# A change to a kernel

A Trainium2 kernel in Tile. Each change is traced through the code before it is run; then its result is given, and at the end why.

## The kernel

This version passes the check below. Parts that the changes do not touch are left out, as marked.

~~~python
from contextlib import ExitStack
import concourse.bass as bass
import concourse.tile as tile
from concourse import mybir
from concourse.bass import ds
from concourse.masks import make_identity
from concourse._compat import with_exitstack
F32 = mybir.dt.float32
BF16 = mybir.dt.bfloat16
I32 = mybir.dt.int32
AF = mybir.ActivationFunctionType
ALU = mybir.AluOpType
AX = mybir.AxisListType
PSUM = bass.MemoryType.PSUM
DRAM = bass.MemoryType.DRAM
P = 128
J = 17
BIG = 1.0e30
LN_EPS = 1e-5
SB = 4
NC = 4
BINS = P // NC
CH = 4
def bins_of_degrees(lam):
    return max(0, int(lam - 3.0 * lam ** 0.5))
def slots_of_blocks(n, lam, blocks):
# ... lines 27 to 33 left out
    out = [[] for _ in range(blocks)]
    for k in range(len(tail) - 1):
        d = k + 1
        mean = n * tail[d]
        if mean < 5e-4 and k > 0:
            break
        d = 0 if d <= low else min(d, low + BINS - 1)
        mean = n * tail[d]
        most = mean + 4.0 * math.sqrt(mean) + 1.0
        for b in range(blocks):
            count = min(P, math.ceil(most) - b * P) if k else P
            if count > 0:
                out[b].append(P)
# ... lines 47 to 69 left out
):
    nc = tc.nc
    N, D = out.shape
    NP = x.shape[0]
    NT = NP // P
    EC = src.shape[1]
    NCH = EC // J
    L, TY, _, _ = Wk.shape
    _, H, RT, HS, _ = Watt.shape
    HP = H // 2
    TG = RT // 16
    TC = TY // NC
    CB = -(-int(N / NC + 2.5 * (N / NC) ** 0.5) // P)
    NB = NC * CB
    NR = NB * P
    LOW = bins_of_degrees(P * EC / N)
    CT = slots_of_blocks(N / NC, P * EC / N, CB) * NC
    KB = [len(c) for c in CT]
    KO = [sum(KB[:b]) for b in range(NB)]
    KS = sum(KB)
    PAD = P * EC + P
    assert D == P and H * HS == D and H == 8 and HS == 16 and EC % J == 0 and NP > N and L == 2
    assert max(KB) * H + P <= 512 and max(KB) <= P and min(KB) >= CH and NR >= NP and NB <= P and TY == NC * TC
    keep = ctx.enter_context(tc.tile_pool(name="keep", bufs=1))
    wts = ctx.enter_context(tc.tile_pool(name="wts", bufs=1))
    dram = ctx.enter_context(tc.tile_pool(name="dram", bufs=1, space=DRAM))
    tabs = [dram.tile([NP * RT, 2 * D], F32, name=f"tab{l}") for l in range(L)]
    kvs = dram.tile([PAD, 1], I32, name="kvs")
    typed = dram.tile([NB, P], I32, name="typed")
    xrd = dram.tile([NR, D], F32, name="xrd")
    hrd = dram.tile([NR, D], F32, name="hrd")
    qrd = [dram.tile([NR, D], F32, name=f"qrd{l}") for l in range(L)]
    ident = keep.tile([P, P], F32, name="ident")
    make_identity(nc, ident)
    ell = keep.tile([P, KS], I32, name="ell")
    neg = keep.tile([P, KS], F32, name="neg")
    degr = keep.tile([P, NB], F32, name="degr")
    nonempty = keep.tile([P, NB], F32, name="nonempty")
    start = keep.tile([P, NB], I32, name="start")
    node = keep.tile([P, NB], I32, name="node")
    row2 = keep.tile([P, TG, NB], I32, name="row2")
    alpha = keep.tile([P, L, NB], F32, name="alpha")
    beta = keep.tile([P, L, NB], F32, name="beta")
    over = keep.tile([1, 1], I32, name="over")
    deepest = keep.tile([1, 1], I32, name="deepest")
    wkqv = wts.tile([P, 3, TY, D], F32, name="wkqv")
    wq0 = wts.tile([P, TY, D], F32, name="wq0")
    wa = wts.tile([P, TY, D], F32, name="wa")
    bdk = wts.tile([P, RT, 2 * HS], F32, name="bdk")
    bdv = wts.tile([P, RT, 2 * HS], F32, name="bdv")
    prit = wts.tile([P, RT], F32, name="prit")
    gt = wts.tile([P, L, D], F32, name="gt")
    bt = wts.tile([P, L, D], F32, name="bt")
    ffw = wts.tile([P, D], F32, name="ffw")
    ffb = wts.tile([1, D], F32, name="ffb")
    one_row = wts.tile([1, P], F32, name="one_row")
    def load_typed(to, w):
        nc.scalar.dma_start(to, w.rearrange("t d o -> d t o"))
    def load_edge_weights(l):
        nc.vector.memset(bdk, 0.0)
        nc.vector.memset(bdv, 0.0)
        for h in range(H):
            s = slice(h * HS, (h + 1) * HS)
            c = slice((h % 2) * HS, (h % 2 + 1) * HS)
            nc.scalar.dma_start(bdk[s, :, c], Watt[l, h].rearrange("t d o -> d t o"))
            nc.scalar.dma_start(bdv[s, :, c], Wmsg[l, h].rearrange("t d o -> d t o"))
            nc.scalar.dma_start(prit[s, :], pri[l, h:h + 1, :].to_broadcast([HS, RT]))
    def scale_edge_weights():
        nc.vector.tensor_scalar(prit, prit, 1.0 / float(HS) ** 0.5, None, op0=ALU.mult)
        nc.vector.tensor_tensor(bdk, bdk, prit.unsqueeze(2).to_broadcast([P, RT, 2 * HS]),
                                op=ALU.mult)
# ... lines 141 to 152 left out
    def superblocks(n):
        k = -(-n // SB)
        for c in range(k):
            yield n * c // k, n * (c + 1) // k - n * c // k
    def rows(ap, i0, k):
        return ap[i0 * P:(i0 + k) * P, :].rearrange("(i p) d -> p i d", p=P)
    def masked(pool, types, ntb, hT, n):
        for t in types:
            xm = pool.tile([P, SB * P], F32, name="xm", bufs=TC)
            nc.vector.scalar_tensor_tensor(xm[:, :n], ntb[:, :n], float(t), hT[:, :n],
                                           op0=ALU.is_equal, op1=ALU.mult)
            yield t, xm
    def typed_linear(pool, types, ntb, hT, n, outs):
        types = list(types)
        for t, xm in masked(pool, types, ntb, hT, n):
            for ps, w in outs:
                nc.tensor.matmul(ps[:, :n], w[:, t, :], xm[:, :n],
                                 start=(t == types[0]), stop=(t == types[-1]))
    def transposed(nps, src_of, k):
        tr = nps.tile([P, SB * P], F32, name="nb")
        for i in range(k):
            nc.tensor.transpose(tr[:, i * P:(i + 1) * P], src_of(i), ident)
        return tr
    def table_block(pool, ps_pool, kT, vT, i, share, bufs, store):
        for tg in range(TG):
            tt = slice(tg * 16, (tg + 1) * 16)
            st = pool.tile([P, 16, 2 * D], F32, name="st", bufs=bufs)
            for half, (yT, bd) in enumerate(((kT, bdk), (vT, bdv))):
                for hp in range(HP):
                    s = slice(hp * 2 * HS, (hp + 1) * 2 * HS)
                    pt = ps_pool.tile([P, SB * P], F32, name="nb").rearrange(
# ... lines 184 to 188 left out
                    if hp in share:
                        nc.vector.tensor_copy(to, pt)
                    else:
                        nc.scalar.copy(to, pt)
                yield
            store(tg, st)
    prep = ctx.enter_context(ExitStack())
    pp = prep.enter_context(tc.tile_pool(name="prep", bufs=1))
    pp2 = prep.enter_context(tc.tile_pool(name="prep2", bufs=2))
    pps = prep.enter_context(tc.tile_pool(name="prep_ps", bufs=1, space=PSUM))
    dsti = pp.tile([P, EC], I32, name="dsti")
    srci = pp.tile([P, EC], I32, name="srci")
    eti = pp.tile([P, EC], I32, name="eti")
    kvi = pp.tile([P, EC], I32, name="kvi")
    nxt = pp.tile([P, 1], I32, name="nxt")
    nti = pp.tile([P, NT], I32, name="nti")
    nc.sync.dma_start(dsti, dst[0:P])
    nc.sync.dma_start(nxt, dst[1:P + 1, 0:1])
    nc.sync.dma_start(srci, src)
    nc.sync.dma_start(eti, etype)
    nc.sync.dma_start(nti, ntype.rearrange("(i p) -> p i", p=P))
    coli = pp.tile([P, P], I32, name="coli")
    nc.gpsimd.iota(coli, pattern=[[1, P]], base=0, channel_multiplier=0)
    rowi = pp.tile([P, 1], I32, name="rowi")
    nc.gpsimd.iota(rowi, pattern=[[0, 1]], base=0, channel_multiplier=1)
    nodef = pp.tile([P, NT], F32, name="nodef")
    nc.gpsimd.iota(nodef, pattern=[[P, NT]], base=0, channel_multiplier=1,
                   allow_small_or_imprecise_dtypes=True)
    colf = pp.tile([P, P], F32, name="colf")
    nc.vector.tensor_copy(colf, coli)
    rowf = pp.tile([P, 1], F32, name="rowf")
    nc.vector.tensor_copy(rowf, rowi)
    ones = pp.tile([P, P], F32, name="ones")
    nc.vector.memset(ones, 1.0)
    colb = pp.tile([P, P], BF16, name="colb")
    nc.vector.tensor_copy(colb, colf)
    below = pp.tile([P, P], F32, name="below")
    nc.vector.tensor_scalar(below, colf, rowf, None, op0=ALU.is_lt)
    above = pp.tile([P, P], F32, name="above")
    nc.vector.tensor_scalar(above, colf, rowf, None, op0=ALU.is_gt)
    nc.vector.scalar_tensor_tensor(kvi, srci, float(RT), eti, op0=ALU.mult, op1=ALU.add)
    falls = pp.tile([P, EC], F32, name="falls", tag="lo")
    nc.vector.tensor_tensor(falls[:, :EC - 1], dsti[:, :EC - 1], dsti[:, 1:], op=ALU.is_gt)
    nc.vector.tensor_tensor(falls[:, EC - 1:], dsti[:, EC - 1:], nxt, op=ALU.is_gt)
    nfalls = pp.tile([P, 1], F32, name="nfalls")
    nc.vector.tensor_reduce(nfalls, falls, axis=AX.X, op=ALU.add)
    nf_ps = pps.tile([1, 1], F32, name="ps")
    nc.tensor.matmul(nf_ps, nfalls, ones[:, 0:1], start=True, stop=True)
    nfi = pp.tile([1, 1], I32, name="nfi")
    nc.vector.tensor_copy(nfi, nf_ps)
    def degrees(got):
        loi = pp.tile([P, EC], I32, name="loi", tag="lo")
        hii = pp.tile([P, EC], I32, name="hii")
        lob = pp.tile([P, EC], BF16, name="lob")
        hib = pp.tile([P, EC], BF16, name="hib")
# ... lines 244 to 247 left out
        deg_ps = pps.tile([P, NT], F32, name="ps")
        for c in range(NCH):
            cols = slice(c * J, (c + 1) * J)
            ol = pp2.tile([P, J, P], BF16, name="ol")
            oh = pp2.tile([P, J, NT], BF16, name="oh")
# ... lines 253 to 257 left out
            for j in range(J):
                nc.tensor.matmul(deg_ps, ol[:, j, :], oh[:, j, :],
                                 start=(c == 0 and j == 0), stop=(c == NCH - 1 and j == J - 1))
            yield
        yield
        deg = pp.tile([P, NT], F32, name="deg")
        nc.vector.tensor_copy(deg, deg_ps)
        tot_ps = pps.tile([P, NT], F32, name="ps")
        nc.tensor.matmul(tot_ps, ones, deg, start=True, stop=True)
        tot = pp.tile([P, NT], F32, name="tot")
        yield
        nc.vector.tensor_copy(tot, tot_ps)
        pre_ps = pps.tile([P, NT], F32, name="ps")
        nc.tensor.matmul(pre_ps, above, deg, start=True, stop=True)
        ptr = pp.tile([P, NT], F32, name="ptr")
# ... lines 273 to 275 left out
        nc.vector.tensor_tensor(ptr, ptr, pre_ps, op=ALU.add)
        got.append((deg, ptr))
        yield
    unsorted = nc.values_load(nfi[0:1, 0:1], min_val=0, max_val=P * EC)
    cnt = dram.tile([NP + P, 1], I32, name="cnt")
    order = dram.tile([P * EC, 2], I32, name="order")
    with tc.If(unsorted > 0):
        found = []
        for _ in degrees(found):
            pass
        ptr = found[0][1]
        ptri = pp.tile([P, NT], I32, name="ptri")
        nc.vector.tensor_copy(ptri, ptr)
        nc.sync.dma_start(cnt[:NP, 0].rearrange("(i p) -> p i", p=P), ptri)
        with tc.For_i(0, EC, 1) as j:
            pair = pp.tile([P, 2], I32, name="pair")
            nc.vector.tensor_copy(pair[:, 0:1], dsti[:, ds(j, 1)])
            nc.vector.tensor_copy(pair[:, 1:2], kvi[:, ds(j, 1)])
            df = pp.tile([P, 1], F32, name="df")
            nc.vector.tensor_copy(df, pair[:, 0:1])
            c0 = pp.tile([P, 1], I32, name="c0")
# ... lines 297 to 299 left out
            dr_ps = pps.tile([P, P], F32, name="ps")
            nc.tensor.transpose(dr_ps, df.to_broadcast([P, P]), ident)
            same = pp.tile([P, P], F32, name="same")
            nc.vector.tensor_scalar(same, dr_ps, df, None, op0=ALU.is_equal)
            prior = pp.tile([P, P], F32, name="prior")
            nc.vector.tensor_tensor(prior, same, below, op=ALU.mult)
            n_same = pp.tile([P, 1], F32, name="n_same")
            nc.vector.tensor_reduce(n_same, same, axis=AX.X, op=ALU.add)
            n_prior = pp.tile([P, 1], F32, name="n_prior")
            nc.vector.tensor_reduce(n_prior, prior, axis=AX.X, op=ALU.add)
            c0f = pp.tile([P, 1], F32, name="c0f")
            nc.vector.tensor_copy(c0f, c0)
            pos = pp.tile([P, 1], I32, name="pos")
            nc.vector.tensor_tensor(pos, n_prior, c0f, op=ALU.add)
            c1 = pp.tile([P, 1], I32, name="c1")
            nc.vector.tensor_tensor(c1, n_same, c0f, op=ALU.add)
            last = pp.tile([P, 1], F32, name="last")
            nc.vector.tensor_scalar(last, n_prior, 1.0, n_same, op0=ALU.add, op1=ALU.is_equal)
            spare = pp.tile([P, 1], F32, name="spare")
# ... lines 319 to 321 left out
            to = pp.tile([P, 1], I32, name="to")
# ... lines 323 to 329 left out
        both = pp.tile([P, EC, 2], I32, name="both")
# ... lines 331 to 334 left out
    zrow = pp.tile([P, 1], I32, name="zrow")
    nc.vector.memset(zrow, 0)
    nc.sync.dma_start(kvs[P * EC:, :], zrow)
    zeros = pp.tile([P, 2 * D], F32, name="zeros")
    nc.vector.memset(zeros, 0.0)
    for r in range(N * RT, NP * RT, P):
        n = min(P, NP * RT - r)
        nc.sync.dma_start(tabs[1][r:r + n, :], zeros[:n])
    with tc.tile_pool(name="tp", bufs=2) as tp, \
            tc.tile_pool(name="tlin", bufs=1, space=PSUM) as tlin, \
            tc.tile_pool(name="tnb", bufs=5, space=PSUM) as tnb:
        def rank_order():
            found = []
            yield from degrees(found)
            deg, ptr = found[0]
            real = pp.tile([P, NT], F32, name="real")
            nc.vector.tensor_scalar(real, nodef, float(N), None, op0=ALU.is_lt)
            nc.vector.tensor_tensor(deg, deg, real, op=ALU.mult)
            clsi = pp.tile([P, NT], I32, name="clsi")
            nc.vector.tensor_single_scalar(clsi, nti, TC.bit_length() - 1,
                                           op=ALU.arith_shift_right)
            key = pp.tile([P, NT], F32, name="key")
            nc.vector.tensor_scalar(key, deg, float(LOW), 0.0, op0=ALU.subtract, op1=ALU.max)
            nc.vector.tensor_scalar(key, key, float(BINS - 1), float(BINS - 1),
                                    op0=ALU.min, op1=ALU.subtract)
            nc.vector.scalar_tensor_tensor(key, clsi, float(BINS), key,
                                           op0=ALU.mult, op1=ALU.subtract)
            none = pp.tile([P, NT], F32, name="none")
            nc.vector.tensor_scalar(none, real, -1.0, -float(NR + P), op0=ALU.add, op1=ALU.mult)
            nc.vector.tensor_tensor(key, key, none, op=ALU.add)
            def keys_of(i0, k):
                oc = pp2.tile([P, SB, P], F32, name="oc")
                nc.vector.tensor_tensor(
                    oc[:, :k], key[:, i0:i0 + k].unsqueeze(2).to_broadcast([P, k, P]),
                    colf.unsqueeze(1).to_broadcast([P, k, P]), op=ALU.is_equal)
                return oc
            hist_ps = pps.tile([P, NT], F32, name="ps")
# ... lines 372 to 378 left out
            hist = pp.tile([P, NT], F32, name="hist")
            nc.vector.tensor_copy(hist, hist_ps)
            tot = pp.tile([P, 1], F32, name="ctot")
            nc.vector.tensor_reduce(tot, hist, axis=AX.X, op=ALU.add)
            same = pp.tile([P, P], F32, name="sameclass")
            sh = BINS.bit_length() - 1
            cc = pp.tile([P, P], I32, name="cc")
            nc.vector.tensor_single_scalar(cc, coli, sh, op=ALU.arith_shift_right)
            rci = pp.tile([P, 1], I32, name="rci")
            nc.vector.tensor_single_scalar(rci, rowi, sh, op=ALU.arith_shift_right)
            rcf = pp.tile([P, 1], F32, name="rcf")
            nc.vector.tensor_copy(rcf, rci)
            nc.vector.tensor_scalar(same, cc, rcf, None, op0=ALU.is_equal)
            first = pp.tile([P, P], F32, name="firstkeys")
            nc.vector.tensor_tensor(first, same, above, op=ALU.mult)
            suf_ps = pps.tile([P, 1], F32, name="ps")
            nc.tensor.matmul(suf_ps, first, tot, start=True, stop=True)
            base = pp.tile([P, NT], F32, name="base")
# ... lines 397 to 399 left out
            suf = pp.tile([P, 1], F32, name="suf")
# ... lines 401 to 403 left out
            cls_ps = pps.tile([P, 1], F32, name="ps")
            nc.tensor.matmul(cls_ps, same, tot, start=True, stop=True)
            yield
            full = pp.tile([P, 1], F32, name="full")
            nc.vector.tensor_scalar(full, cls_ps, float(CB * P), None, op0=ALU.is_gt)
            nf2_ps = pps.tile([P, 1], F32, name="ps")
            nc.tensor.matmul(nf2_ps, ones, full, start=True, stop=True)
            yield
            fits = pp.tile([P, 1], F32, name="fits")
            nc.vector.tensor_scalar(fits, nf2_ps, 0.0, None, op0=ALU.is_le)
            yield
            rank = pp.tile([P, NT], F32, name="rank")
            for i0, k in superblocks(NT):
                oc = keys_of(i0, k)
                c_ps = pps.tile([P, SB, P], F32, name="ps")
# ... lines 419 to 431 left out
            ranki = pp.tile([P, NT], I32, name="ranki")
            nc.vector.tensor_copy(ranki, rank)
            parts = pp.tile([P, 2, NT], I32, name="parts")
            nc.vector.tensor_single_scalar(parts[:, 0], ranki, P - 1, op=ALU.bitwise_and)
            nc.vector.tensor_single_scalar(parts[:, 1], ranki, 7, op=ALU.arith_shift_right)
            partf = pp.tile([P, 2, NT], F32, name="partf")
            nc.vector.tensor_copy(partf, parts)
            say = pp.tile([P, NT, 4], F32, name="say")
# ... lines 440 to 443 left out
            say_ps = pps.tile([P, 4, NB], F32, name="ps")
            for i0, k in superblocks(NT):
                sl = slice(i0, i0 + k)
                ol = pp2.tile([P, SB, P], F32, name="rl", bufs=1)
# ... lines 448 to 450 left out
                oh = pp2.tile([P, SB, NB], F32, name="rh", bufs=1)
# ... lines 452 to 454 left out
                ov = pp2.tile([P, SB, 4, NB], F32, name="rv", bufs=1)
# ... lines 456 to 463 left out
            meta = pp.tile([P, 4, NB], F32, name="meta")
# ... lines 465 to 468 left out
            gap = pp.tile([P, NB], F32, name="gap")
# ... lines 470 to 476 left out
            some = pp.tile([P, NB], I32, name="some")
            nc.vector.tensor_scalar(some, meta[:, 0], -1.0, float(NP - 1),
                                    op0=ALU.add, op1=ALU.min)
            ty_ps = pps.tile([NB, P], F32, name="ps")
            nc.tensor.transpose(ty_ps, meta[:, 3], ident)
            yield
            tyr = pp.tile([NB, P], I32, name="tyr")
# ... lines 484 to 486 left out
            for i0, k in superblocks(NB):
                for b in range(i0, i0 + k):
                    nc.gpsimd.indirect_dma_start(
                        out=ell[:, KO[b]:KO[b] + KB[b]], out_offset=None, in_=kvs[:],
                        in_offset=bass.IndirectOffsetOnAxis(ap=start[:, b:b + 1], axis=0))
                    nc.vector.tensor_scalar(neg[:, KO[b]:KO[b] + KB[b]], colf[:, :KB[b]],
                                            degr[:, b:b + 1], -BIG, op0=ALU.is_ge, op1=ALU.mult)
                yield
                xr = tp.tile([P, SB, D], F32, name="xr")
# ... lines 496 to 501 left out
            onehot = pp.tile([P, NB, TY], F32, name="onehot", tag="both")
# ... lines 503 to 505 left out
            for l in range(L):
                sk = pp2.tile([P, TY], F32, name="sk")
                nc.scalar.dma_start(sk, skip[l:l + 1, :].to_broadcast([P, TY]))
                nc.scalar.activation(sk, sk, AF.Sigmoid)
                oa = pp.tile([P, NB, TY], F32, name="oa", tag="hii")
# ... lines 511 to 517 left out
            room = pp.tile([P, NB], F32, name="room")
# ... lines 519 to 526 left out
            two = pp.tile([P, 2], F32, name="two")
# ... lines 528 to 531 left out
            two_ps = pps.tile([2, P], F32, name="ps")
            nc.tensor.transpose(two_ps, two, ident)
            yield
            most = pp.tile([2, 1], F32, name="most")
            nc.vector.tensor_reduce(most, two_ps, axis=AX.X, op=ALU.max)
            mt_ps = pps.tile([1, 2], F32, name="ps")
            nc.tensor.transpose(mt_ps, most, ident[0:2, 0:2])
            yield
            nc.vector.tensor_copy(over, mt_ps[:, 0:1])
            nc.vector.tensor_scalar(deepest, mt_ps[:, 1:2], 1.0, None, op0=ALU.max)
            yield
        ranking = rank_order()
        def linears0(got, i0, k):
            n = k * P
            hr = tp.tile([P, SB, D], F32, name="hr")
            nc.sync.dma_start(hr[:, :k], rows(x, i0, k))
            ntb = tp.tile([P, SB * P], I32, name="ntb")
            nc.sync.dma_start(
                ntb[:, :n], ntype[i0 * P:i0 * P + n].unsqueeze(0).to_broadcast([P, n]))
            yield
            tr = tlin.tile([P, SB * P], F32, name="l0")
            for i in range(k):
                nc.tensor.transpose(tr[:, i * P:(i + 1) * P], hr[:, i, :], ident)
            hT = tp.tile([P, SB * P], F32, name="hT")
            nc.scalar.copy(hT[:, :n], tr[:, :n])
            ps = [tlin.tile([P, SB * P], F32, name=f"l{i}") for i in range(2)]
            yield
            for t, xm in masked(tp, range(TY), ntb, hT, n):
                for i in range(2):
                    nc.tensor.matmul(ps[i][:, :n], wkqv[:, i, t, :], xm[:, :n],
                                     start=(t == 0), stop=(t == TY - 1))
                yield
            kT, vT = (tp.tile([P, SB * P], F32, name=f"yT{i}") for i in range(2))
            nc.scalar.copy(kT[:, :n], ps[0][:, :n])
            nc.scalar.copy(vT[:, :n], ps[1][:, :n])
            got.append((kT, vT))
            yield
        got = []
        sbs = list(superblocks(NT))
        for _ in linears0(got, *sbs[0]):
            next(ranking, None)
        for s, (i0, k) in enumerate(sbs):
            beside = linears0(got, *sbs[s + 1]) if s + 1 < len(sbs) else iter(())
            for i in range(k):
                def store(tg, st, b=i0 + i):
                    nc.sync.dma_start(
                        tabs[0].rearrange("(n g t) c -> g n (t c)", g=TG, t=16)[
                            tg, b * P:(b + 1) * P, :],
                        st.rearrange("p t c -> p (t c)"))
                for half, _ in enumerate(table_block(tp, tnb, *got[s], i, (1,), 3, store)):
                    next(beside, None)
                    if half % 4 == 3:
                        next(beside, None)
                    next(ranking, None)
            for _ in beside:
                pass
        for _ in ranking:
            pass
    prep.close()
    def arm(fast):
        puts = []
        STB = 3 if fast else 2
        ep = ctx2.enter_context(tc.tile_pool(name="ep", bufs=2))
        npl = ctx2.enter_context(tc.tile_pool(name="npl", bufs=1))
        qwp = ctx2.enter_context(tc.tile_pool(name="qwp", bufs=2, space=PSUM))
        accp = ctx2.enter_context(tc.tile_pool(name="accp", bufs=2, space=PSUM))
        nps = ctx2.enter_context(tc.tile_pool(name="nps", bufs=4, space=PSUM))
        sbs = []
        if fast:
            for c in range(NC):
                for i0, k in superblocks(CB):
                    sbs.append((c * CB + CB - i0 - k, k, range(c * TC, (c + 1) * TC)))
            sbs.sort(key=lambda sb: sb[0])
        else:
            sbs = [(i0, k, range(TY)) for i0, k in superblocks(NB)]
        def types_of(i0, k):
            ntb = npl.tile([P, SB * P], I32, name="ntb", bufs=3)
            nc.sync.dma_start(
                ntb[:, :k * P],
                typed.rearrange("b p -> (b p)")[i0 * P:(i0 + k) * P].unsqueeze(0)
                .to_broadcast([P, k * P]))
            return ntb
        def old_rows(of, i0, k):
            hr = npl.tile([P, SB, D], F32, name="hr", bufs=3)
            nc.sync.dma_start(hr[:, :k], rows(of, i0, k))
            return hr
        def q_rows(ps, k):
            qT = npl.tile([P, SB * P], F32, name="qT")
            nc.scalar.copy(qT[:, :k * P], ps[:, :k * P])
            yield
            tq = transposed(nps, lambda i: qT[:, i * P:(i + 1) * P], k)
            q = ep.tile([P, SB, D], F32, name="q")
            nc.scalar.copy(q[:, :k].rearrange("p i d -> p (i d)"), tq[:, :k * P])
            return q
        def queries0(got, i0, k, types):
            ntb, hr = types_of(i0, k), old_rows(xrd, i0, k)
            hT = transposed(nps, lambda i: hr[:, i, :], k)
            yield
            ps = nps.tile([P, SB * P], F32, name="nb")
            typed_linear(npl, types, ntb, hT, k * P, [(ps, wq0)])
            yield
            q = yield from q_rows(ps, k)
            got.append((q, ntb, hr))
        def queries1(got, i0, k, types):
            q = ep.tile([P, SB, D], F32, name="q")
            nc.sync.dma_start(q[:, :k], rows(qrd[1], i0, k))
            got.append((q, types_of(i0, k), old_rows(hrd, i0, k)))
            yield
        def edges(l):
            queries = queries1 if l else queries0
            got, work = [], []
            for _ in queries(got, *sbs[0]):
                pass
            def spread(gen, steps, slots):
                work.append([gen, steps / slots, 0.0])
            def tick(n):
                for w in list(work):
                    w[2] += w[1] * n
                    while w[2] >= 1.0 and w in work:
                        w[2] -= 1.0
                        if next(w[0], work) is work:
                            work.remove(w)
            def rush(gen):
                for w in list(work):
                    if gen is None or w[0] is gen:
                        work.remove(w)
                        for _ in w[0]:
                            pass
            def slots(s):
                return sum(KB[b] for b in range(sbs[s][0], sbs[s][0] + sbs[s][1]))
            def query(s, i):
                qw = qwp.tile([P, 512], F32, name="qw")
                nc.scalar.copy(qw[:, :D], got[s][0][:, i, :])
                return qw
            def weighed(s, i, chunks, kvt, w, sums, den):
                nc.vector.tensor_reduce(den[:, i, :], w.rearrange("p k h -> p h k"),
                                        axis=AX.X, op=ALU.add)
                acc = accp.tile([P, CH, D], F32, name="acc")
                for (j0, j1), kv in zip(chunks, kvt):
                    c = j1 - j0
                    v = kv[:, :c, D:]
                    to = v if j0 else acc
                    nc.vector.tensor_tensor(
                        to.rearrange("p k (h d) -> p k h d", h=H),
                        v.rearrange("p k (h d) -> p k h d", h=H),
                        w[:, j0:j1, :].unsqueeze(3).to_broadcast([P, c, H, HS]), op=ALU.mult)
                    if j0:
                        nc.vector.tensor_tensor(acc[:, :c], v, acc[:, :c], op=ALU.add)
                    yield
                nc.vector.tensor_reduce(sums[:, i, :], acc.rearrange("p k c -> p c k"),
                                        axis=AX.X, op=ALU.add)
                i0, k, _ = sbs[s]
                if i == k - 1:
                    rush(None if s + 1 == len(sbs) else nodes_of.get(s - 1))
                    hag = normalized(sums, den, i0, k)
                    nodes_of[s] = nodes(l, *sbs[s], hag, *got[s][1:])
                    spread(nodes_of[s], (9 + 4 * k) if l == 0 else 12, 0.9 * slots(s))
            nodes_of = {}
            sums_of = None
            qw = query(0, 0)
            for s, (i0, k, types) in enumerate(sbs):
                asked = None
                if s + 1 < len(sbs):
                    asked = queries(got, *sbs[s + 1])
                    spread(asked, 8, slots(s))
                sums = ep.tile([P, SB, D], F32, name="sums")
                den = ep.tile([P, SB, H], F32, name="den")
                for i in range(k):
                    b = i0 + i
                    K = KB[b]
                    a = ep.tile([P, max(KB), H], F32, name="a")
                    w = qw[:, D:D + K * H].rearrange("p (k h) -> p k h", h=H)
                    chunks = [(j, min(j + CH, K)) for j in range(0, K, CH)]
                    kvt = []
                    for j0, j1 in chunks:
                        kv = ep.tile([P, CH, 2 * D], F32, name="kv", bufs=12)
                        kvt.append(kv)
                        for j in range(j0, j1):
                            at = KO[b] + j
                            get = nc.gpsimd.indirect_dma_start(
                                out=kv[:, j - j0, :], out_offset=None, in_=tabs[l][:],
                                in_offset=bass.IndirectOffsetOnAxis(ap=ell[:, at:at + 1], axis=0))
                            if l == 1:
                                for put in puts:
                                    tc.add_manual_dep(
                                        get.ins, put.ins.name,
                                        mybir.DependencyInfo(mybir.DependencyClass.Sync,
                                                             mybir.DependencyReason.DATA),
                                        reason="rows of the table")
                                puts.clear()
                        kk = kv[:, :j1 - j0, :D]
                        nc.vector.tensor_tensor(
                            kk, kk, qw[:, :D].unsqueeze(1).to_broadcast([P, j1 - j0, D]),
                            op=ALU.mult)
                        nc.vector.tensor_reduce(a[:, j0:j1, :],
                                                kk.rearrange("p k (h d) -> p k h d", h=H),
                                                axis=AX.X, op=ALU.add)
                        tick((j1 - j0) / 2)
                        if sums_of:
                            next(sums_of, None)
                        tick((j1 - j0) / 2)
                    if sums_of:
                        for _ in sums_of:
                            pass
                    av = a[:, :K, :]
                    nc.vector.tensor_tensor(
                        av, av, neg[:, KO[b]:KO[b] + K].unsqueeze(2).to_broadcast([P, K, H]),
                        op=ALU.add)
                    m = ep.tile([P, H], F32, name="m")
                    nc.vector.tensor_reduce(m, av.rearrange("p k h -> p h k"), axis=AX.X,
                                            op=ALU.max)
                    nc.vector.tensor_tensor(av, av, m.unsqueeze(1).to_broadcast([P, K, H]),
                                            op=ALU.subtract)
                    nc.scalar.activation(w, av, AF.Exp)
                    sums_of = weighed(s, i, chunks, kvt, w, sums, den)
                    if i + 1 < k:
                        qw = query(s, i + 1)
                    elif asked:
                        rush(asked)
                        qw = query(s + 1, 0)
            for _ in sums_of:
                pass
            rush(None)
        def normalized(acc, den, i0, k):
            rd = ep.tile([P, SB, H], F32, name="rd")
            nc.vector.reciprocal(rd[:, :k], den[:, :k])
            nc.vector.tensor_tensor(
                rd[:, :k], rd[:, :k],
                nonempty[:, i0:i0 + k].unsqueeze(2).to_broadcast([P, k, H]), op=ALU.mult)
            hag = ep.tile([P, SB, D], F32, name="hag")
            nc.vector.tensor_tensor(
                hag[:, :k].rearrange("p i (h d) -> p (i h) d", h=H),
                acc[:, :k].rearrange("p i (h d) -> p (i h) d", h=H),
                rd[:, :k].rearrange("p i h -> p (i h)").unsqueeze(2).to_broadcast([P, k * H, HS]),
                op=ALU.mult)
            return hag
        def rstd_of(mv, k):
            v = npl.tile([P, SB], F32, name="v")
            nc.vector.tensor_scalar(v[:, :k], mv[:, :k, 1], LN_EPS, None, op0=ALU.add)
            gi = npl.tile([P, SB], I32, name="gi")
            nc.vector.tensor_single_scalar(gi[:, :k], v[:, :k].bitcast(I32), 1,
                                           op=ALU.arith_shift_right)
            ri = npl.tile([P, SB], I32, name="ri")
            nc.vector.tensor_scalar(ri[:, :k], gi[:, :k], -1.0, float(0x5F3759DF),
                                    op0=ALU.mult, op1=ALU.add)
            nc.vector.tensor_scalar(v[:, :k], v[:, :k], -0.5, None, op0=ALU.mult)
            rs = ri.bitcast(F32)
            t = npl.tile([P, SB], F32, name="t")
            for _ in range(3):
                nc.vector.tensor_tensor(t[:, :k], rs[:, :k], rs[:, :k], op=ALU.mult)
                nc.vector.tensor_tensor(t[:, :k], t[:, :k], v[:, :k], op=ALU.mult)
                nc.vector.scalar_tensor_tensor(rs[:, :k], t[:, :k], 1.5, rs[:, :k],
                                               op0=ALU.add, op1=ALU.mult)
            return rs
        def stats(mv, i, what):
            bn = npl.tile([P, 6], F32, name="bn", bufs=2)
            nc.vector.bn_stats(bn, what)
            nc.vector.bn_aggr(mv[:, i, :], bn)
        def nodes(l, i0, k, types, hag, ntb, hr):
            n = k * P
            last = l == L - 1
            final = fast and i0 + k == NB
            late = []
            def steps(gen):
                for _ in gen:
                    for what in late:
                        what[0] -= 1
                    while late and late[0][0] <= 0:
                        late.pop(0)[1]()
                    yield
            hb = npl.tile([P, SB, D], F32, name="hb")
            for i in range(k):
                nc.scalar.activation(hb[:, i, :], hr[:, i, :], AF.Copy,
                                     scale=beta[:, l, i0 + i:i0 + i + 1])
            hT = transposed(nps, lambda i: hag[:, i, :], k)
            yield
            y = nps.tile([P, SB * P], F32, name="nb")
            typed_linear(npl, types, ntb, hT, n, [(y, wa)])
            yield
            th = npl.tile([P, SB * P], F32, name="th")
            nc.scalar.activation(th[:, :n], y[:, :n], AF.Tanh, scale=0.5)
            yield
            nc.vector.scalar_tensor_tensor(th[:, :n], th[:, :n], 1.0, y[:, :n],
                                           op0=ALU.add, op1=ALU.mult)
            t2 = transposed(nps, lambda i: th[:, i * P:(i + 1) * P], k)
            yield
            hs = npl.tile([P, SB, D], F32, name="hs")
            mv = npl.tile([P, SB, 2], F32, name="mv")
            for i in range(k):
                nc.vector.scalar_tensor_tensor(
                    hs[:, i, :], t2[:, i * P:(i + 1) * P], alpha[:, l, i0 + i:i0 + i + 1],
                    hb[:, i, :], op0=ALU.mult, op1=ALU.add)
                stats(mv, i, hs[:, i, :])
            yield
            rs = rstd_of(mv, k)
            for i in range(k):
                nc.vector.scalar_tensor_tensor(hs[:, i, :], hs[:, i, :], mv[:, i, 0:1], gt[:, l],
                                               op0=ALU.subtract, op1=ALU.mult)
                nc.vector.scalar_tensor_tensor(hs[:, i, :], hs[:, i, :], rs[:, i:i + 1], bt[:, l],
                                               op0=ALU.mult, op1=ALU.add)
            hT = transposed(nps, lambda i: hs[:, i, :], k)
            yield
            if not last:
                if fast and i0 == 0:
                    scale_edge_weights()
                nc.sync.dma_start(rows(hrd, i0, k), hs[:, :k])
                ps = [nps.tile([P, SB * P], F32, name="nb") for _ in range(3)]
                typed_linear(npl, types, ntb, hT, n, [(ps[i], wkqv[:, i]) for i in range(3)])
                yield
                kT, vT = (npl.tile([P, SB * P], F32, name=f"kvT{i}") for i in range(2))
                for to, of in zip((kT, vT), ps):
                    nc.scalar.copy(to[:, :n], of[:, :n])
                q = yield from q_rows(ps[2], k)
                nc.sync.dma_start(rows(qrd[1], i0, k), q[:, :k])
                yield
                for i in range(k):
                    def scatter(tg, st, b):
                        put = nc.gpsimd.indirect_dma_start(
                            out=tabs[1].rearrange("(n t) c -> n (t c)", t=16),
                            out_offset=bass.IndirectOffsetOnAxis(ap=row2[:, tg, b:b + 1], axis=0),
                            in_=st.rearrange("p t c -> p (t c)"), in_offset=None,
                            bounds_check=NP * TG - 1, oob_is_err=False)
                        if fast:
                            for other in puts:
                                tc.declare_no_dep(put.ins, other.ins, reason="rows of other nodes")
                            puts.append(put)
                    def store(tg, st, b=i0 + i):
                        late.append([2, lambda: scatter(tg, st, b)])
                    yield from steps(table_block(ep, nps, kT, vT, i, (1, 3) if final else (),
                                                 STB, store))
                while late:
                    yield from steps(iter((0,)))
                return
            h2 = npl.tile([P, SB * P], F32, name="h2", tag="th")
            nc.scalar.copy(h2[:, :n], hT[:, :n])
            xr = npl.tile([P, SB, D], F32, name="xr", tag="hb")
            nc.sync.dma_start(xr[:, :k], rows(xrd, i0, k))
            f = nps.tile([P, SB * P], F32, name="nb")
            for i in range(k):
                s = slice(i * P, (i + 1) * P)
                nc.tensor.matmul(f[:, s], h2[:, s], ffw, start=True, stop=False)
                nc.tensor.matmul(f[:, s], one_row, ffb, start=False, stop=False)
                nc.tensor.matmul(f[:, s], ident, xr[:, i, :], start=False, stop=True)
                stats(mv, i, f[:, s])
            yield
            rs = rstd_of(mv, k)
            o = npl.tile([P, SB, D], F32, name="o")
            for i in range(k):
                nc.vector.tensor_scalar(o[:, i, :], f[:, i * P:(i + 1) * P], mv[:, i, 0:1],
                                        rs[:, i:i + 1], op0=ALU.subtract, op1=ALU.mult)
                if final:
                    put_out(o, i0, i)
            yield
            yield
            for i in range(0 if final else k):
                put_out(o, i0, i)
        def put_out(o, i0, i):
            b = i0 + i
            nc.gpsimd.indirect_dma_start(
                out=out, out_offset=bass.IndirectOffsetOnAxis(ap=node[:, b:b + 1], axis=0),
                in_=o[:, i, :], in_offset=None, bounds_check=N - 1, oob_is_err=False)
        def edges_any(l):
            with tc.tile_pool(name="sp", bufs=1) as sp:
                if l == 0:
                    for i0, k, types in sbs:
                        got = []
                        for _ in queries0(got, i0, k, types):
                            pass
                        nc.sync.dma_start(rows(qrd[0], i0, k), got[0][0][:, :k])
                qa = sp.tile([P, NB, D], F32, name="qa")
                nc.sync.dma_start(qa, qrd[l].rearrange("(b p) d -> p b d", p=P))
                acc = sp.tile([P, NB, D], F32, name="sacc")
                den = sp.tile([P, NB, H], F32, name="sden")
                m = sp.tile([P, NB, H], F32, name="sm")
                left = sp.tile([P, NB], F32, name="left")
                pos = sp.tile([P, NB], I32, name="pos")
                nc.vector.memset(acc, 0.0)
                nc.vector.memset(den, 0.0)
                nc.vector.memset(m, -BIG)
                nc.vector.tensor_copy(left, degr)
                nc.vector.tensor_copy(pos, start)
                rounds = nc.values_load(deepest[0:1, 0:1], min_val=1, max_val=P * EC)
                with tc.For_i(0, rounds, 1):
                    for b in range(NB):
                        ki = sp.tile([P, 1], I32, name="ki", bufs=2)
                        nc.gpsimd.indirect_dma_start(
                            out=ki, out_offset=None, in_=kvs[:],
                            in_offset=bass.IndirectOffsetOnAxis(ap=pos[:, b:b + 1], axis=0))
                        kv = sp.tile([P, 2 * D], F32, name="skv", bufs=2)
                        nc.gpsimd.indirect_dma_start(
                            out=kv, out_offset=None, in_=tabs[l][:],
                            in_offset=bass.IndirectOffsetOnAxis(ap=ki[:, 0:1], axis=0))
                        off = sp.tile([P, 1], F32, name="off", bufs=2)
                        nc.vector.tensor_scalar(off, left[:, b:b + 1], 0.0, -BIG,
                                                op0=ALU.is_le, op1=ALU.mult)
                        nc.vector.tensor_tensor(kv[:, :D], kv[:, :D], qa[:, b, :], op=ALU.mult)
                        e = sp.tile([P, 2, H], F32, name="se", bufs=2)
                        a = sp.tile([P, H], F32, name="sa", bufs=2)
# ... lines 930 to 932 left out
                        mn = sp.tile([P, H], F32, name="smn", bufs=2)
# ... lines 934 to 946 left out
                    nc.vector.tensor_scalar(pos, pos, 1.0, float(PAD - 1),
                                            op0=ALU.add, op1=ALU.min)
                nc.vector.tensor_scalar(den, den, 1e-30, None, op0=ALU.max)
                for i0, k, types in sbs:
                    hag = normalized(acc[:, i0:i0 + k], den[:, i0:i0 + k], i0, k)
                    for _ in nodes(l, i0, k, types, hag, types_of(i0, k),
                                   old_rows(hrd if l else xrd, i0, k)):
                        pass
        for l in range(L):
            if l == 0:
# ... lines 957 to 959 left out
                if not fast:
                    scale_edge_weights()
            else:
                load_typed(wa, Wa[1])
            if fast:
                edges(l)
            else:
                edges_any(l)
    full = nc.values_load(over[0:1, 0:1], min_val=0, max_val=1)
# ... lines 969 to 975 left out
_WEIGHTS = ['Wk', 'Wq', 'Wv', 'Wa', 'Watt', 'Wmsg', 'pri', 'skip', 'ln_g', 'ln_b', 'ff_w', 'ff_b']
def _padded(a, shape, fill):
    import numpy as _np
    a = _np.asarray(a)
    out = _np.full(shape, fill, a.dtype)
    out.reshape(-1)[:a.size] = a.reshape(-1)
    return out
def kernel(**inputs):
    import numpy as _np
    import concourse.bacc as _bacc
    from concourse.bass_utils import run_bass_kernel_spmd as _run
    n, d = inputs["x"].shape
    e = inputs["src"].shape[0]
# ... lines 989 to 1001 left out
    for name, a in given.items():
        arrays[f"in_{name}_dram"] = a
        args.append(nc.dram_tensor(f"in_{name}_dram", a.shape, mybir.dt.from_np(a.dtype),
                                   kind="ExternalInput").ap())
    args.append(nc.dram_tensor("out_0_dram", (n, d), F32, kind="ExternalOutput").ap())
# ... lines 1007 to 1011 left out
~~~

## The check

Each version is built for the chip and then run in the instruction-level simulator with its race detector on. The run must end, and the outputs must be finite and agree with the reference within bounds. A version can fail by a data race, a semaphore race, a deadlock, NaN or inf, wrong values, a read of memory that it has not written, or a refusal by the build. The simulator fills memory that was never written with NaN and refuses most reads of bytes that still belong to an earlier tile. Tile gives a tile its slot at its first write; tiles of one tag take their slots in the order in which the code first writes them, while other ready work may be reordered; a deadlock over slots is found when the kernel is built.

## Change 1, to the kernel above

~~~diff
--- before.py
+++ after.py
@@ -615,12 +615,12 @@
             hr = npl.tile([P, SB, D], F32, name="hr", bufs=3)
             nc.sync.dma_start(hr[:, :k], rows(of, i0, k))
             return hr
-        def q_rows(ps, k):
+        def q_rows(ps, k, tag):
             qT = npl.tile([P, SB * P], F32, name="qT")
             nc.scalar.copy(qT[:, :k * P], ps[:, :k * P])
             yield
             tq = transposed(nps, lambda i: qT[:, i * P:(i + 1) * P], k)
-            q = ep.tile([P, SB, D], F32, name="q")
+            q = ep.tile([P, SB, D], F32, name="q", tag=tag, bufs=2 if tag == "q" else 1)
             nc.scalar.copy(q[:, :k].rearrange("p i d -> p (i d)"), tq[:, :k * P])
             return q
         def queries0(got, i0, k, types):
@@ -630,7 +630,7 @@
             ps = nps.tile([P, SB * P], F32, name="nb")
             typed_linear(npl, types, ntb, hT, k * P, [(ps, wq0)])
             yield
-            q = yield from q_rows(ps, k)
+            q = yield from q_rows(ps, k, "q")
             got.append((q, ntb, hr))
         def queries1(got, i0, k, types):
             q = ep.tile([P, SB, D], F32, name="q")
@@ -645,18 +645,18 @@
             def spread(gen, steps, slots):
                 work.append([gen, steps / slots, 0.0])
             def tick(n):
-                for w in list(work):
+                if work:
+                    w = work[0]
                     w[2] += w[1] * n
-                    while w[2] >= 1.0 and w in work:
+                    while w[2] >= 1.0:
                         w[2] -= 1.0
                         if next(w[0], work) is work:
-                            work.remove(w)
-            def rush(gen):
-                for w in list(work):
-                    if gen is None or w[0] is gen:
-                        work.remove(w)
-                        for _ in w[0]:
-                            pass
+                            work.pop(0)
+                            break
+            def rush(gen=None):
+                while work and (gen is None or any(w[0] is gen for w in work)):
+                    for _ in work.pop(0)[0]:
+                        pass
             def slots(s):
                 return sum(KB[b] for b in range(sbs[s][0], sbs[s][0] + sbs[s][1]))
             def query(s, i):
@@ -682,18 +682,17 @@
                                         axis=AX.X, op=ALU.add)
                 i0, k, _ = sbs[s]
                 if i == k - 1:
-                    rush(None if s + 1 == len(sbs) else nodes_of.get(s - 1))
                     hag = normalized(sums, den, i0, k)
-                    nodes_of[s] = nodes(l, *sbs[s], hag, *got[s][1:])
-                    spread(nodes_of[s], (9 + 4 * k) if l == 0 else 12, 0.9 * slots(s))
-            nodes_of = {}
+                    nxt = min(s + 1, len(sbs) - 1)
+                    spread(nodes(l, *sbs[s], hag, *got[s][1:]), (12 + 4 * k) if l == 0 else 12,
+                           slots(nxt) - 0.5 * KB[sbs[nxt][0]])
             sums_of = None
             qw = query(0, 0)
             for s, (i0, k, types) in enumerate(sbs):
                 asked = None
                 if s + 1 < len(sbs):
                     asked = queries(got, *sbs[s + 1])
-                    spread(asked, 8, slots(s))
+                    spread(asked, 6, 0.5 * KB[i0])
                 sums = ep.tile([P, SB, D], F32, name="sums")
                 den = ep.tile([P, SB, H], F32, name="den")
                 for i in range(k):
@@ -751,14 +750,14 @@
                         qw = query(s + 1, 0)
             for _ in sums_of:
                 pass
-            rush(None)
+            rush()
         def normalized(acc, den, i0, k):
             rd = ep.tile([P, SB, H], F32, name="rd")
             nc.vector.reciprocal(rd[:, :k], den[:, :k])
             nc.vector.tensor_tensor(
                 rd[:, :k], rd[:, :k],
                 nonempty[:, i0:i0 + k].unsqueeze(2).to_broadcast([P, k, H]), op=ALU.mult)
-            hag = ep.tile([P, SB, D], F32, name="hag")
+            hag = ep.tile([P, SB, D], F32, name="hag", bufs=1)
             nc.vector.tensor_tensor(
                 hag[:, :k].rearrange("p i (h d) -> p (i h) d", h=H),
                 acc[:, :k].rearrange("p i (h d) -> p (i h) d", h=H),
@@ -841,7 +840,7 @@
                 kT, vT = (npl.tile([P, SB * P], F32, name=f"kvT{i}") for i in range(2))
                 for to, of in zip((kT, vT), ps):
                     nc.scalar.copy(to[:, :n], of[:, :n])
-                q = yield from q_rows(ps[2], k)
+                q = yield from q_rows(ps[2], k, "qn")
                 nc.sync.dma_start(rows(qrd[1], i0, k), q[:, :k])
                 yield
                 for i in range(k):
~~~

### Trace

1. Hunks in order.
 - `q_rows` gains `tag`. Its `q` tile in `ep` takes tag "q" with 2 slots, or another tag with 1.
 - `queries0` passes "q".
 - `tick` and `rush` treat `work` as a queue: only `work[0]` advances, and `rush` drains from the head.
 - `weighed` loses its `rush`, and `nodes_of` goes. Node rates become `(12 + 4 * k)` or 12 steps over `slots(nxt) - 0.5 * KB[sbs[nxt][0]]`. Queries become 6 steps over half a block.
 - The tail calls `rush()`.
 - `hag` in `ep` goes from 2 slots to 1.
 - `nodes` passes "qn".
 No semaphore, PSUM tag, bank or index is written differently.

2. Space. `q` is `[P, SB, D]` F32, 4·128·4 = 2048 bytes per partition. Before, `q` had 2 slots and `hag` 2, 8192 bytes. After, `q` has 2, "qn" 1 and `hag` 1, also 8192 bytes. `queries1` allocates `ep.tile(..., name="q")` without a tag, so it takes the name "q" and the pool's 2 slots, the same count that `q_rows` gives for "q". No growth, in either arm.

3. Names. `nodes_of` appears in the old code only in lines that the diff removes. `nxt` inside `weighed` is assigned there, so it is local and hides the prep tile of that name, which `weighed` never reads. `rush(asked)` and `rush()` both fit the signature. The divisor `slots(nxt) - 0.5 * KB[...]` is positive, since `slots` includes that KB and `min(KB) >= CH`. No Python error follows.

4. Queue by hand, superblocks 0, 1, 2. Before the loop `queries(got, *sbs[0])` is drained, so `got[0]` exists.
 - s=0: work = [asked1]. In layer 0 `queries0` has three yields, so four `next` calls finish it. The rate is 6/(0.5·KB). With KB=12 that is 1 step per slot, done after 4 slots.
 - s=1: work = [asked2]; it ends within block 0. Block 0 also advances `weighed` of superblock 0's last block. Its last `next`, or the drain `for _ in sums_of`, appends nodes0 around the end of block 0.
 - s=2: work = [rest of nodes0, asked3]; then nodes1 is appended at the end of block 0.
 `got` is appended in superblock order because the asked generators finish in queue order.

5. Does `query(s + 1, 0)` ever find `got[s + 1]` missing? Just before it stands `rush(asked)`. If asked is still queued, the `any(w[0] is gen ...)` test keeps popping from the head until asked has been run out. If it has finished, its `got.append` has run. `tick` pops only when `next` returns the sentinel, after which `break` leaves the loop with the finished entry gone. Closed by `rush(asked)`.

6. Rate of nodes in layer 0. Yields up to the `qrd[1]` store number nine. `table_block` yields once per half and tg, 2·TG per block; its body is partly left out but that yield is printed. The `late` tail adds up to two. With TG=2 that is 9 + 4k + 2, and one ending call: 12 + 4k. Nodes start near the end of block 0, so the slots left in the superblock plus half of the next block 0 make exactly the divisor. TG is not printed as a number. A larger TG slows nodes, but the order of the generators in `work` comes from the queue, not from the rate.

7. Can `ntb` or `hr` (3 slots each) be asked for a fourth live tile? At a middle trip s, asked(s+1) writes `ntb` and `hr` for s+1, taking the slots of s-2. The last readers of those are `hb` and `typed_linear` in nodes(s-2). At that time the queue is [nodes(s-2), asked(s+1)], since nodes(s-2) was appended in superblock s-1, before `spread(asked...)` of s. Only the head advances, so nodes(s-2) has emitted all its reads first. Live are s-1, s, s+1: three. This is now enforced by queue order.

8. Two slots of "q". q(s+1) takes the slot of q(s-1), whose last read is `query(s-1, k-1)`, emitted in superblock s-1 at the block before its last (or, for k=1, at the end of s-2). Node tiles no longer share this tag, so nodes cannot take a third place between. Closed.

9. One slot of "qn". Its write by `nc.scalar.copy(q[:, :k]...)` in nodes(s) comes after the store `nc.sync.dma_start(rows(qrd[1], i0, k), q[:, :k])` of nodes(s-1), because nodes generators run one after another. The Trainium skill's page on DMA says issuing order alone does not order completion; here Tile holds the slot until the store releases it. `k` may differ per superblock, but each store reads only `[:, :k]`, which its own copy wrote.

10. One slot of `hag`, the riskiest item. `normalized` for s writes `hag` while nodes(s-1) must have read its own in the transposes of its first step. normalized(s) is emitted around the end of block 0 of superblock s+1. nodes(s-1) entered the queue around the end of block 0 of s, behind only asked(s+1), which has ended by then or is drained by `rush(asked)`. With k=3 and KB=12 throughout, nodes(s-1) has 24 slots left in s at 24 steps over 30 slots, about 19 steps. The first was made within two slots. So the transposes are emitted well before the next write. For k=1 the leftovers run at the head of s+1's block 0 at 16 steps over half a block, still before its end.

11. End of the loop. The old code drained everything before the last `normalized`; now `for _ in sums_of` calls it first and `rush()` drains afterwards. nodes(last-1) was queued in the last superblock's block 0 and ticked over its remaining blocks, so with k of 2 or more its `hag` reads are emitted before the last `hag` write. Would k=1 in the last superblock break this? Then nodes(last-1) would not have started, and the last write would wait on transposes emitted later. `superblocks(CB)` splits evenly; a first part of 1 arises only at CB=1, as CB=5 gives 2 and 3. CB=1 means roughly N below 400. N is not printed, but even then the waiting multiply is on VectorE while the transposes on TensorE depend only on older tiles. A small residual doubt remains.

12. `npl` single slots and PSUM. `qT` is shared by `queries0` and `nodes`; its write and transposes straddle a yield. One generator now runs to its end before another starts, so no second writer comes between. In "nb" with 4 slots, `nodes` holds `hT` and three `ps` at once, exactly 4, and no queries can take one between. The banks and matmul starts are as before: `start=(t == types[0])` in each tile.

13. Layer change. `rush()` empties the queue before `edges(1)`, so every scatter is in `puts` (the `late` tail drains within the generator) before the first layer-1 gather takes its manual dependencies and `puts.clear()` runs. `load_typed(wa, Wa[1])` also follows all layer-0 uses of `wa`. `scale_edge_weights()` runs in nodes of i0 == 0, the first after sorting and first in the queue, before any `table_block`.

14. The general arm calls `normalized` and drains `nodes` at once, so one `hag` slot suffices there; `edges_any` is partly left out, but those calls are printed.

15. Weighing up: no access loses its writer or its order. The riskiest is the single `hag` slot; the queue in `tick`, with `rush(asked)` and the rate counted in step 10, puts the `hag` reads of nodes(s-1) before the next write. The forecast is a pass, with a slot deadlock as the small remaining chance.

Verdict before the run: it passes the check (chance of passing: 87 in 100).

### Result

The version passed the check.

## Why change 1 passed

A near version deadlocked:

~~~text
DeadlockException: Deadlock detected!
Tile q_7682 (needed by I-7683, InstTensorCopy from kernel.py::624) is waiting for a slot of tag 'q' (without tag= or offset=, a tile's tag is its name) of pool 'ep' (bufs=2); all of that tag's slots are held by q_6960, q_7438.
Tile nb_7697 (needed by I-7698, InstMatmult from kernel.py::185) is waiting for a slot of tag 'nb' (without tag= or offset=, a tile's tag is its name) of pool 'nps' (bufs=4); all of that tag's slots are held by nb_7677, nb_7688, nb_7691, nb_7694.
If the tiles on a line above must be live at the same time, raise bufs= for their tag or give some of them another tag.
  line 1006, in kernel: with tile.TileContext(nc) as tc:
~~~

From that version to this one:

~~~diff
--- before.py
+++ after.py
@@ -616,10 +616,10 @@
             nc.sync.dma_start(hr[:, :k], rows(of, i0, k))
             return hr
-        def q_rows(ps, k):
+        def q_rows(ps, k, tag):
             qT = npl.tile([P, SB * P], F32, name="qT")
             nc.scalar.copy(qT[:, :k * P], ps[:, :k * P])
             yield
             tq = transposed(nps, lambda i: qT[:, i * P:(i + 1) * P], k)
-            q = ep.tile([P, SB, D], F32, name="q")
+            q = ep.tile([P, SB, D], F32, name="q", tag=tag, bufs=2 if tag == "q" else 1)
             nc.scalar.copy(q[:, :k].rearrange("p i d -> p (i d)"), tq[:, :k * P])
             return q
@@ -631,5 +631,5 @@
             typed_linear(npl, types, ntb, hT, k * P, [(ps, wq0)])
             yield
-            q = yield from q_rows(ps, k)
+            q = yield from q_rows(ps, k, "q")
             got.append((q, ntb, hr))
         def queries1(got, i0, k, types):
@@ -758,5 +758,5 @@
                 rd[:, :k], rd[:, :k],
                 nonempty[:, i0:i0 + k].unsqueeze(2).to_broadcast([P, k, H]), op=ALU.mult)
-            hag = ep.tile([P, SB, D], F32, name="hag")
+            hag = ep.tile([P, SB, D], F32, name="hag", bufs=1)
             nc.vector.tensor_tensor(
                 hag[:, :k].rearrange("p i (h d) -> p (i h) d", h=H),
@@ -841,5 +841,5 @@
                 for to, of in zip((kT, vT), ps):
                     nc.scalar.copy(to[:, :n], of[:, :n])
-                q = yield from q_rows(ps[2], k)
+                q = yield from q_rows(ps[2], k, "qn")
                 nc.sync.dma_start(rows(qrd[1], i0, k), q[:, :k])
                 yield
~~~

The place most likely to break is the 2-slot tag "q" of `ep`. Superblock s still reads q(s) in `query(s, i)`, while q(s+1) is written at the fourth step of `spread(asked, 6, 0.5 * KB[i0])`. `nodes` of s-1, running beside it, then writes its own q at its ninth step. In the near version all three share "q".

With k=3 and equal KB, nine steps at 24 per 2.5·KB slots take 0.9·KB, inside block 1, before `query(s, 2)`, the last reader of q(s), is emitted. The message fits: q_7682 waits with q_6960 and q_7438 holding both slots. Likely I-7683 is the copy in `nodes`, the two holders are q(s) and q(s+1), and the later ScalarE copies, which would free nb_7688, nb_7691 and nb_7694 and run the next `query`, stand behind it.

Here `q_rows(ps[2], k, "qn")` takes that tile out; only its own store frees it. `hag` with `bufs=1` pays the 2048 bytes per partition. In the earlier passing kernel all shared "q" too; slower pacing likely put the node write after the last query (k is not printed).

The deciding rule, that a first write waits for a free slot of its tag, comes from the message.

On a chip. No chip run of this version is shown, and a pass in the simulator leaves that open.

The trace in hindsight. The forecast was right. Step 8 decided it: "Node tiles no longer share this tag". Step 9 closes the new slot through its store, and step 10 closes `hag`.

Step 6 is false at "make exactly the divisor": the remaining slots are slots(s+1) less its first block, plus half of the first block of s+2. That equals the divisor only if those two blocks have the same KB, and `nxt` is clamped at the end. No verdict hangs on it. Step 6 also takes TG=2, which is not printed.

Other recounts hold: 2048 and 8192 bytes, four calls, nine yields, 19 steps, four "nb" tiles. The pass settles step 11's doubt for the tested sizes only; CB=1 was not shown to be run.

To carry over. When background generators are re-paced or queued, count for each pool tag the tiles still to be read by later code when another generator writes the same tag; a helper called from two of them may need a separate tag.
